# A change to a kernel

A Trainium2 kernel in raw Bass. Each change is traced through the code before it is run; then its result is given, and at the end why.

## The inputs

From the reference program:

~~~python
kernel_name = 'mk_gnn_ffn_d2_gnn_r16_41ebc5'
~~~

The reference program's inputs, by name, type and shape:

~~~text
x: float32 [6250, 256]
src: int32 [100000]
dst: int32 [100000]
edge_weight: float32 [100000]
L0_gnn_weight_l: float32 [256, 256]
L0_gnn_bias_l: float32 [256]
L0_gnn_weight_r: float32 [256, 256]
L0_gnn_bias_r: float32 [256]
L0_ffn_Wr: float32 [256, 8]
L0_ffn_br: float32 [8]
L0_ffn_W1: float32 [8, 256, 256]
L0_ffn_b1: float32 [8, 256]
L0_ffn_g1: float32 [8, 256]
L0_ffn_be1: float32 [8, 256]
L0_ffn_m1: float32 [8, 256]
L0_ffn_v1: float32 [8, 256]
L0_ffn_W2: float32 [8, 256, 256]
L0_ffn_b2: float32 [8, 256]
L0_ffn_g2: float32 [8, 256]
L0_ffn_be2: float32 [8, 256]
L0_ffn_m2: float32 [8, 256]
L0_ffn_v2: float32 [8, 256]
L0_ffn_Wo: float32 [8, 256, 256]
L0_ffn_bo: float32 [8, 256]
L1_gnn_weight: float32 [256, 256]
L1_gnn_bias: float32 [256]
L1_ffn_router_w: float32 [32, 256]
L1_ffn_router_b: float32 [32]
L1_ffn_W1: float32 [32, 256, 64]
L1_ffn_b1: float32 [32, 64]
L1_ffn_W2: float32 [32, 64, 256]
L1_ffn_b2: float32 [32, 256]
~~~

## The kernel

This version passes the check below. Parts that the changes do not touch are left out, as marked.

~~~python
import itertools
import math
from contextlib import ExitStack
import numpy as np
import concourse.bass as bass
from concourse import mybir
F32 = mybir.dt.float32
F32R = mybir.dt.float32r
BF16 = mybir.dt.bfloat16
I32 = mybir.dt.int32
U32 = mybir.dt.uint32
ALU = mybir.AluOpType
ACT = mybir.ActivationFunctionType
AX = mybir.AxisListType
P = 128
N_NODES = 6250
D = 256
F = D // P
# ... lines 19 to 23 left out
GT = 7
GROUPS = 7
# ... lines 26 to 32 stand in the diff
TR = EDGE_TILES // GT
REACH = U
GS = 4
# ... lines 36 to 39 left out
TABLE_ROWS = ROWS + P
NTILES = ROWS // P
NG = -(-NTILES // GS)
# ... lines 43 to 51 left out
LIST = E_PAD + P
SCANS = 7
FARS = 5
# ... lines 55 to 61 stand in the diff
TILES = GROUPS * GT
HALF = 4
# ... lines 64 to 71 left out
def build(nc, x, src, dst, wgt, wl, wr, bl, br, gw, gbr, w1, b1, g1, be1, m1, v1,
          w2, b2, g2, be2, m2, v2, wo, bo, lw, lb, rw, rb, mw1, mb1r, mw2, mb2, out):
    ctx = ExitStack()
    with ctx:
        def sb(name, shape, dt=F32):
            return ctx.enter_context(nc.sbuf_tensor(name, shape, dt))
        taken = []
        def sem(name):
            taken.append(nc.alloc_semaphore(name))
            return taken[-1]
        def fresh():
            nc.clear_and_free_semaphores(list(taken))
            taken.clear()
            nc.all_engine_barrier()
        h_tab = [nc.dram_tensor("h_tab0", (ROWS, D), F32, kind="Internal").ap(),
                 nc.dram_tensor("h_tab1", (ROWS, 2 * D), F32, kind="Internal").ap()]
        acc_tab = [[nc.dram_tensor(f"acc_tab{i}_{u}", (TABLE_ROWS, D), F32, kind="Internal").ap()
                    for u in range(TABLES[i])] for i in range(2)]
# ... lines 90 to 92 left out
        ident = sb("ident", [P, P])
        lower = sb("lower", [P, P])
# ... lines 95 to 101 left out
        apart = sb("apart", [1, 1], I32)
        bank = [ctx.enter_context(nc.psum_tensor(f"bank{i}", [P, 512], F32)) for i in range(8)]
        acc = sb("acc", [P, GT, D])
        part = sb("part", [P, GT, D])
# ... lines 106 to 112 left out
        def wait_apart(eng, semaphore, value):
            eng.wait_ge(semaphore, value)
            eng.sem_inc(s_apart, 1)
        def node_rows(table, g):
            return table[bass.ds(g * (GT * P), GT * P), :].rearrange("(k p) d -> p k d", p=P)
# ... lines 118 to 164 left out
        def ln_vector(dve, g, s, acc=acc, xn=xn):
# ... lines 166 to 775 left out
        def edge_block(layer, gather_f, scatter_f, scatter_rows):
# ... lines 777 to 786 left out
            s_clear = sem(f"{n}_clear")
            with ExitStack() as c2, nc.Block() as block:
                def sb2(name, shape, dt=F32):
                    return c2.enter_context(nc.sbuf_tensor(f"{n}_{name}", shape, dt))
                zeros = sb2("zeros", [P, 2560])
                row = [sb2(f"row{b}", [P, U * P], I32) for b in range(2)]
# ... lines 793 to 798 left out
                parts = h_tab[layer].shape[1] // D
# ... lines 800 to 806 stand in the diff
                    body(0)
                    with eng.Fori(1, EGROUPS // 2) as i:
                        body(i)
                @block.sync
# ... lines 811 to 818 stand in the diff
                        def body(i):
                            for b in range(2):
                                if later(i):
                                    wait_apart(sp, s_count, i * (2 * U) + (b - 1) * U)
                                sp.dma_start(row[b][:, :], scatter_rows[bass.ds((i * 2 + b) * (U * P), U * P)]
                                             .partition_broadcast(P)).then_inc(s_row[b], 16)
                        pairs_of(sp, body)
                @block.vector
                def _(dve):
# ... lines 828 to 862 left out
                def _(pool):
                    with pool.If(pool.value_load(apart[:, :], min_val=0, max_val=1) == 1):
# ... lines 865 to 873 left out
                        def scatter(g, b, u, first=False):
# ... lines 875 to 877 left out
                            nc.gpsimd.indirect_dma_start(
                                tabs[u], bass.IndirectOffsetOnAxis(sidx[b][:, u:u + 1], 0), summed[:, b, u, :],
                                None, bounds_check=TABLE_ROWS - 1, oob_is_err=True,
                                compute_op=ALU.add).then_inc(s_scatter[u], 16)
# ... lines 882 to 888 stand in the diff
                        with pool.Fori(1, EGROUPS // 2) as i:
# ... lines 890 to 900 left out
                def _(pe):
                    with pe.If(pe.value_load(apart[:, :], min_val=0, max_val=1) == 1):
                        def body(i):
                            for b in range(2):
                                g = i * 2 + b
                                for u in range(U):
                                    pe.wait_ge(s_weights, g * U + u + 1)
                                    pe.wait_ge(s_gather[b][u], i * 16 + 16)
                                    if later(i):
                                        pe.wait_ge(s_copy, g * U - 2 * U + u + 1)
                                    for i_part in range(parts):
                                        last = nc.tensor.matmul(bank[b * U + u][:, 0:D], wmat[:, b, u, :],
                                                                got[:, b, u, i_part * D:i_part * D + D],
                                                                start=(i_part == 0), stop=(i_part == parts - 1))
                                    last.then_inc(s_sum, 1)
                        pairs_of(pe, body)
                @block.scalar
                def _(act):
                    with act.If(act.value_load(apart[:, :], min_val=0, max_val=1) == 1):
                        def body(i):
                            for b in range(2):
                                g = i * 2 + b
                                for u in range(U):
                                    act.wait_ge(s_sum, g * U + u + 1)
                                    if later(i):
                                        act.wait_ge(s_scatter[u], g * 16 - 16)
                                    nc.scalar.activation(summed[:, b, u, :], bank[b * U + u][:, 0:D],
                                                         ACT.Copy).then_inc(s_copy, 1)
                        pairs_of(act, body)
        class Tables:
            def __init__(s, n):
# ... lines 932 to 955 stand in the diff
                    with sp.If(sp.value_load(apart[:, :], min_val=0, max_val=1) == 1):
# ... lines 957 to 975 stand in the diff
# ... lines 976 to 980 left out
            s_prod = sem("f_prod")
            s_accin = sem("f_accin")
            s_sum = sem("f_sum")
# ... lines 984 to 1005 left out
            s_xn4 = sem("f_xn4")
# ... lines 1007 to 1012 stand in the diff
            s_wlo = sem("f_wlo")
            s_small = sem("f_small")
# ... lines 1015 to 1024 left out
            gws = sb3("gws", [P, F, EXPERTS0])
            gbs = sb3("gbs", [P, EXPERTS0])
            HI_A, LO_A, HI_B, STACK = 0, 32, 64, 64 + EXPERTS0
# ... lines 1028 to 1034 stand in the diff
            mhi = sb3("mhi", [P, 2, U, D], F32R)
            mlo = sb3("mlo", [P, 2, U, D], F32R)
            hot = sb3("hot", [P, 2, U, 2 * P], F32R)
            stats = sb3("stats", [P, GS, 6])
            stats4 = sb3("stats4", [P, GS, 6])
            mean = sb3("mean", [P, NTILES, 2])
# ... lines 1041 to 1057 left out
            PIECES = [(l, e) for e in range(EXPERTS0) for l in range(3)]
# ... lines 1059 to 1063 left out
            def width(g):
                return WIDTHS[g]
            def tile(g, k):
                return FIRST_TILE[g] + k
            READY = [edges_end(tile(g, width(g) - 1)) for g in range(NG)]
# ... lines 1069 to 1074 left out
            AT = [{begin(n) + d: n for n in range(STEPS)} for d in range(5)]
# ... lines 1076 to 1092 stand in the diff
            USE_AT = {u[0]: i for i, u in enumerate(USES)}
# ... lines 1094 to 1101 stand in the diff
                t, r = divmod(s, U)
# ... lines 1103 to 1109 left out
            def row(g, k):
                return store[g % 3][:, k, :]
            def group_rows(g, a=0, b=None):
                return store[g % 3][:, a:width(g) if b is None else b, :]
            def before(k):
                return (acc[:, 4, :], acc[:, 5, :], acc[:, 6, :], part[:, 6, :])[k]
            def behind(j, w=2):
                return (part, xn)[j][:, 4:4 + w, :]
# ... lines 1118 to 1120 left out
            def pair_of(buf, j, w):
                return buf[:, :, 2 * j * P:(2 * j + w) * P].rearrange("p f (k n) -> p f k n", n=P)
            def turned(w):
                return bank[3][:, 0:w * D].rearrange("p (k f n) -> p f k n", k=w, f=F)
# ... lines 1125 to 1129 left out
            def _(pool):
                nc.gpsimd.iota(iota_i[:, :], pattern=[[1, 2 * P]], base=0, channel_multiplier=0).then_inc(s_iota, 1)
                for s in range(EGROUPS):
                    if s >= RING0:
                        wait_apart(pool, s_mlo, s - RING0 + 1)
                    for u in range(U):
                        nc.gpsimd.indirect_dma_start(
                            got[:, s % RING0, u, :], None, h_tab[0],
                            bass.IndirectOffsetOnAxis(gidx0[:, s * U + u:s * U + u + 1], 0),
                            bounds_check=ROWS - 1, oob_is_err=True).then_inc(s_got[s % RING0], 16)
            @block.sync
            def _(sp):
# ... lines 1142 to 1152 left out
                for l, arrs in enumerate(((b1, g1, be1, m1, v1), (b2, g2, be2, m2, v2))):
                    for a, arr in enumerate(arrs):
                        sp.dma_start(bnp[:, l, a], arr).then_inc(s_small, 16)
# ... lines 1156 to 1162 stand in the diff
                for i in range(NPIECE):
                    piece(i)
                load(2)
                for g in range(NG):
                    if g == NG - 1:
                        wait_apart(sp, s_lo[1], STEPS)
# ... lines 1169 to 1177 stand in the diff
                            sp.dma_start(h_tab[1][tile(g, k) * P:tile(g, k) * P + P, D:2 * D],
                                         before(k)).then_inc(s_hst, 16)
                    if g + 3 < NG:
# ... lines 1181 to 1185 left out
            def _(act):
# ... lines 1187 to 1217 left out
                def read_bank(i):
                    _, what, g, j = USES[i]
                    w = pair_width(g, j)
                    if what == "turn":
# ... lines 1222 to 1226 left out
                        nc.scalar.activation(pair_of(xraw, j, w), turned(w), ACT.Copy).then_inc(s_free, 1)
                    elif what == "gateT":
                        act.wait_ge(s_made, i + 1)
                        n = width(g) * P
# ... lines 1231 to 1245 stand in the diff
                for s in range(SLOTS):
                    if s in AT[2]:
# ... lines 1248 to 1253 stand in the diff
                        relus(0, AT[0][s])
                    if s + 1 in FFN:
                        g = FFN.index(s + 1)
# ... lines 1257 to 1274 left out
                        nc.scalar.activation(scale[:, t:t + w], var[:, t:t + w], ACT.Sqrt).then_inc(s_sd4, 1)
# ... lines 1276 to 1282 stand in the diff
                        act.wait_ge(s_bn, 1)
                        nc.scalar.activation(scl[:, :, :, :], bnt[:, :, :, :], ACT.Sqrt).then_inc(s_bnroot, 1)
                    for i in range(s * PACE, min(s * PACE + PACE, NPIECE)):
# ... lines 1286 to 1289 left out
            def _(pe):
# ... lines 1291 to 1336 left out
                def make_bank(i):
                    _, what, g, j = USES[i]
# ... lines 1339 to 1341 left out
                    if what == "turn":
                        pe.wait_ge(s_xn, tile(g, 2 * j + w))
                        for k in range(w):
                            for f in range(F):
                                last = nc.tensor.transpose(bank[3][:, k * D + f * P:k * D + (f + 1) * P],
# ... lines 1347 to 1353 stand in the diff
                                                        xraw[:, f, k * P:(k + 1) * P], gws[:, f, :],
                                                        start=(f == 0), stop=(f == F - 1))
                    elif what == "gateT":
                        pe.wait_ge(s_gate, 5 * g + 5)
# ... lines 1358 to 1381 stand in the diff
                        layer(0, AT[0][s])
                    if s < EGROUPS:
# ... lines 1384 to 1391 left out
            def _(dve):
# ... lines 1393 to 1461 left out
                def output_bias(i, s):
# ... lines 1463 to 1465 left out
                    added = [OUTS[n + 1] for n in range(g * EXPERTS0, (g + 1) * EXPERTS0) if begin(n) + 4 <= s]
# ... lines 1467 to 1471 left out
                def lower_gates(i):
                    _, _, g, _ = USES[i]
                    n = width(g) * P
                    dve.wait_ge(s_ghi, 2 * g + 2)
# ... lines 1476 to 1489 stand in the diff
                    if s in AT[4]:
                        add_out(AT[4][s], s)
                    if s - 1 in USE_AT and USES[USE_AT[s - 1]][1] == "bias":
                        output_bias(USE_AT[s - 1], s)
                    if s + 1 < EGROUPS:
# ... lines 1495 to 1502 stand in the diff
                        lower_half(0, AT[0][s])
                    if s - 1 in USE_AT and USES[USE_AT[s - 1]][1] == "gateT":
# ... lines 1505 to 1524 left out
                    if s - 1 in READY:
                        g = READY.index(s - 1)
                        t, w = tile(g, 0), width(g)
                        dve.wait_ge(s_sd, g + 1)
# ... lines 1529 to 1535 stand in the diff
                            nc.vector.tensor_scalar(before(k), row(g, k), mean[:, t + k, 0:1], scale[:, t + k:t + k + 1],
                                                    ALU.subtract, ALU.mult).then_inc(s_xn, 1)
# ... lines 1538 to 1556 left out
                    if s in NORM4:
                        g = NORM4.index(s)
                        t, w = tile(g, 0), width(g)
                        dve.wait_ge(s_sd4, g + 1)
# ... lines 1561 to 1568 stand in the diff
                        t, w = tile(g, 0), width(g)
                        dve.wait_ge(s_xn4, t + w)
# ... lines 1571 to 1577 stand in the diff
                    if s == 3:
                        dve.wait_ge(s_bos, 5)
                        nc.vector.tensor_tensor(bos[HI_B:HI_B + EXPERTS0, :], braw,
                                                bos[HI_A:HI_A + EXPERTS0, :].bitcast(F32), ALU.subtract).then_inc(s_bos, 1)
# ... lines 1582 to 1598 left out
                    for i in range(s * PACE, min(s * PACE + PACE, NPIECE)):
                        l, e = PIECES[i]
                        dve.wait_ge(s_whi, i + 1)
                        nc.vector.tensor_tensor(wlo[l][:, e], raw[i % 3], whi[l][:, e].bitcast(F32),
                                                ALU.subtract).then_inc(s_wlo, 1)
# ... lines 1604 to 1610 stand in the diff
            s_got = [sem(f"n1_got{r}") for r in range(RING)]
# ... lines 1612 to 1615 left out
            s_prod = sem("n1_prod")
            s_accin = sem("n1_accin")
            s_sum = sem("n1_sum")
            s_stats = sem("n1_stats")
            s_aggr = sem("n1_aggr")
            s_var = sem("n1_var")
# ... lines 1622 to 1627 stand in the diff
# ... lines 1628 to 1631 left out
            s_oht = sem("n1_oht")
# ... lines 1633 to 1645 left out
            def lent(shape):
                n = math.prod(shape)
                flat = list_cols[:, lent_to[0]:lent_to[0] + n]
                lent_to[0] += n
                return flat if len(shape) == 1 else flat.rearrange("p (a b) -> p a b", b=shape[1])
# ... lines 1651 to 1679 left out
            mf = sb4("n1_mf", [P, 1])
            oh = sb4("n1_oh", [P, 2, EXPERTS1])
# ... lines 1682 to 1687 stand in the diff
            iota_f = lent([2 * P])
# ... lines 1689 to 1697 left out
            PIECES = [(w1h[:, :, w1_at[i]:w1_at[i + 1]], w1l[:, :, w1_at[i]:w1_at[i + 1]],
# ... lines 1699 to 1707 left out
# ... lines 1708 to 1714 stand in the diff
            def edges_end(t):
                return min(t * U + U + 1, EGROUPS)
            def tile_at(s, lag):
                t, r = divmod(s - lag - U, U)
                return t if r == 0 and 0 <= t < NTILES else None
            def step_at(s):
                return s - FIRST if 0 <= s - FIRST < NG * PAIRS else None
            def width(g):
                return WIDTHS[g]
            def window_of(s):
# ... lines 1725 to 1734 stand in the diff
                return (t + GS - WIDTHS[0]) // GS
            def row_group(g):
                return xn if g % 3 == 2 else rows[:, g % 3 * GS:g % 3 * GS + GS, :]
            def row(t):
                g = group_of(t)
                return row_group(g)[:, t - FIRST_TILE[g], :]
# ... lines 1741 to 1744 left out
            def _(pool):
                nc.gpsimd.iota(iota_i[:, :], pattern=[[0, 2], [1, P]], base=0, channel_multiplier=0).then_inc(s_node, 1)
                window_bases(node_i[:, :], s_node)
                pool.wait_ge(s_gidx, 1)
                for s in range(EGROUPS):
                    if s == RING:
                        nc.gpsimd.iota(io_i[:, :], pattern=[[1, EXPERTS1]], base=0, channel_multiplier=0).then_inc(s_sel, 1)
                        v = sel_f[0:EXPERTS1, :].rearrange("e (x h) -> e x h", h=HID1)
                        pool.wait_ge(s_fill, 1)
                        nc.gpsimd.affine_select(out=v, in_=v, compare_op=ALU.not_equal, fill=0.0, base=0,
                                                pattern=[[-1, EXPERTS1], [0, HID1]], channel_multiplier=1).then_inc(s_sel, 1)
                    if s >= RING:
                        wait_apart(pool, s_prod, s - RING + 1)
                    for u in range(U):
                        nc.gpsimd.indirect_dma_start(
                            got[:, s % RING, u, :], None, h_tab[1],
                            bass.IndirectOffsetOnAxis(gidx[:, s * U + u:s * U + u + 1], 0),
                            bounds_check=ROWS - 1, oob_is_err=True).then_inc(s_got[s % RING], 16)
            @block.sync
            def _(sp):
# ... lines 1765 to 1768 left out
                for g in range(NG + 2):
                    if g < NG:
                        if g:
                            wait_apart(sp, s_accin, g * 16)
                        if g == 2:
                            wait_apart(sp, s_wsplit, len(WEIGHT_SLOTS))
                        if g >= 3:
# ... lines 1776 to 1781 stand in the diff
# ... lines 1782 to 1792 left out
                sp.wait_ge(s_st, 16 * NG)
            @block.scalar
            def _(act):
                act.wait_ge(s_keep, 1)
# ... lines 1797 to 1802 stand in the diff
# ... lines 1803 to 1830 left out
                    if s in WEIGHT_SLOTS:
# ... lines 1832 to 1836 left out
                        upper, _, raw, _ = PIECES[LOAD_ORDER[i]]
                        nc.scalar.activation(upper, raw, ACT.Copy).then_inc(s_wup, 1)
            @block.tensor
            def _(pe):
                def edges(s):
# ... lines 1842 to 1848 stand in the diff
                        w_h, w_l = hot_h[:, s % HOTS, u, :], hot_l[:, s % HOTS, u, :]
# ... lines 1850 to 1892 left out
                for s in range(SLOTS):
# ... lines 1894 to 1899 left out
                    if n is not None:
                        if n == 0:
# ... lines 1902 to 1907 stand in the diff
                        pe.wait_ge(s_xt, 2 * t)
# ... lines 1909 to 1912 left out
                    t = tile_at(s, AT_LOG)
                    if t is not None:
                        pe.wait_ge(s_wt, 112)
                        pe.wait_ge(s_xt, 2 * t + 1)
                        pe.wait_ge(s_oht, t)
                        for f in range(F):
                            last = nc.tensor.matmul(bank[3][:, 0:EXPERTS1], xnt[:, f, :], rws[:, f, :],
                                                    start=(f == 0), stop=(f == F - 1))
                        last.then_inc(s_log, 1)
                    t = tile_at(s, AT_MASK)
# ... lines 1923 to 1928 stand in the diff
# ... lines 1929 to 1931 left out
                nc.vector.tensor_tensor(rel_n[:, :], dst_f[:, :], node_i[:, :], ALU.subtract).then_inc(s_node, 1)
# ... lines 1933 to 1953 left out
# ... lines 1954 to 1959 stand in the diff
# ... lines 1960 to 1966 left out
                    if n is not None:
# ... lines 1968 to 1971 left out
# ... lines 1972 to 1989 stand in the diff
                        dve.wait_ge(s_aggr, t + 1)
                        nc.vector.tensor_scalar(var[:, t:t + 1], mean[:, t, 1:2], LN_EPS, None, ALU.add).then_inc(s_var, 1)
# ... lines 1992 to 2056 left out
def kernel(x, src, dst, edge_weight, L0_gnn_weight_l, L0_gnn_bias_l, L0_gnn_weight_r, L0_gnn_bias_r,
# ... lines 2058 to 2088 left out
    for name, a in zip(INS, arrays):
        a = np.ascontiguousarray(a)
        feeds[f"in_{name}"] = a
        args.append(nc.dram_tensor(f"in_{name}", a.shape, mybir.dt.from_np(a.dtype), kind="ExternalInput").ap())
# ... lines 2093 to 2096 left out
~~~

## The check

Each version is built for the chip and then run in the instruction-level simulator with its race detector on. The run must end, and the outputs must be finite and agree with the reference within bounds. A version can fail by a data race, a semaphore race, a deadlock, NaN or inf, wrong values, a read of memory that it has not written, or a refusal by the build. The simulator fills memory that was never written with NaN and refuses most reads of bytes that still belong to an earlier tile.

## Change 1, to the kernel above

~~~diff
--- before.py
+++ after.py
@@ -26,7 +26,7 @@
 ROWS = GROUPS * GT * P
 W4 = 4 * P
 U = 4
-TABLES = (U, U)
+TABLES = (U, U + 1)
 EDGE_TILES = 784
 E_PAD = EDGE_TILES * P
 EGROUPS = EDGE_TILES // U
@@ -55,7 +55,7 @@
 WIN_TILES = 2 * U
 WINDOWS = (EDGE_TILES - 2 * U) // WIN_TILES + 2
 HALF_NODES = P // 2
-HOTS = 4
+HOTS = 3
 EARLY = 3
 SHARES = ((2, 2, 2, 1, 2, 2, 3),) * 5 + ((1,) * GT,) + ((0,) * GT,) * (GROUPS - 6)
 SORTED = tuple(itertools.accumulate(itertools.chain(*SHARES), initial=EARLY * SB))
@@ -800,7 +800,8 @@
                 got = sb2("got", [P, 2, U, parts * D])
                 summed = sb2("summed", [P, 2, U, D])
                 h = h_tab[layer]
-                tabs = acc_tab[layer]
+                tabs = acc_tab[layer][-U:]
+                filled = TABLES[layer] - U
                 def later(i):
                     return not isinstance(i, int)
                 def pairs_of(eng, body):
@@ -811,8 +812,9 @@
                 def _(sp):
                     with sp.If(sp.value_load(apart[:, :], min_val=0, max_val=1) == 1):
                         sp.wait_ge(s_zero, 1)
-                        sp.dma_start(tabs[0][ROWS:TABLE_ROWS, :], zeros[:, 0:D]).then_inc(s_clear, 16)
-                        for u in range(1, U):
+                        if not filled:
+                            sp.dma_start(tabs[0][ROWS:TABLE_ROWS, :], zeros[:, 0:D]).then_inc(s_clear, 16)
+                        for u in range(0 if filled else 1, U):
                             flat = tabs[u].rearrange("(p r) d -> p (r d)", p=P)
                             for c in range(5):
                                 sp.dma_start(flat[:, c * 2560:(c + 1) * 2560], zeros[:, :]).then_inc(s_clear, 16)
@@ -882,7 +884,7 @@
                         nc.gpsimd.memset(zeros[:, :], 0.0).then_inc(s_zero, 1)
                         for u in range(U):
                             gather(0, 0, u)
-                        pool.wait_ge(s_clear, 16 * (1 + 5 * (U - 1)))
+                        pool.wait_ge(s_clear, 16 * (5 * U if filled else 1 + 5 * (U - 1)))
                         for u in range(U):
                             gather(0, 1, u)
                             scatter(0, 0, u, first=True)
@@ -932,24 +934,25 @@
                 s.load = sem(f"{n}_tload")
                 s.used = sem(f"{n}_tused")
         def tables_load(sp, g, s, layer, acc_free):
-            n = TABLES[layer]
+            n = U
+            tabs = acc_tab[layer][-U:]
             acc_free()
-            sp.dma_start(acc[:, :, :], node_rows(acc_tab[layer][0], g)).then_inc(s.load, 16)
+            sp.dma_start(acc[:, :, :], node_rows(tabs[0], g)).then_inc(s.load, 16)
             for u in range(1, n):
                 wait_apart(sp, s.load, g * (16 * n) + 16 * u)
                 wait_apart(sp, s.used, g * (n - 1) + u - 1)
-                sp.dma_start(part[:, :, :], node_rows(acc_tab[layer][u], g)).then_inc(s.load, 16)
-        def tables_add(dve, g, s, layer):
-            n = TABLES[layer]
+                sp.dma_start(part[:, :, :], node_rows(tabs[u], g)).then_inc(s.load, 16)
+        def tables_add(dve, g, s):
+            n = U
             for u in range(1, n):
                 dve.wait_ge(s.load, g * (16 * n) + 16 * u + 16)
                 if u > 1:
                     dve.wait_ge(s.used, g * (n - 1) + u - 1)
                 nc.vector.tensor_tensor(acc[:, :, :], acc[:, :, :], part[:, :, :], ALU.add).then_inc(s.used, 1)
             dve.wait_ge(s.used, g * (n - 1) + n - 1)
-        def sum_tables(layer):
-            tb = Tables(f"t{layer}")
-            s_back = sem(f"t{layer}_back")
+        def sum_tables():
+            tb = Tables("t0")
+            s_back = sem("t0_back")
             with nc.Block() as block:
                 @block.sync
                 def _(sp):
@@ -957,19 +960,80 @@
                         with sp.Fori(0, GROUPS) as g:
                             def acc_free():
                                 wait_apart(sp, s_back, g * 16)
-                            tables_load(sp, g, tb, layer, acc_free)
+                            tables_load(sp, g, tb, 0, acc_free)
                             wait_apart(sp, tb.used, g * (U - 1) + U - 1)
-                            sp.dma_start(node_rows(acc_tab[layer][0], g), acc[:, :, :]).then_inc(s_back, 16)
+                            sp.dma_start(node_rows(acc_tab[0][0], g), acc[:, :, :]).then_inc(s_back, 16)
                         sp.wait_ge(s_back, 16 * GROUPS)
                 @block.vector
                 def _(dve):
                     with dve.If(dve.value_load(apart[:, :], min_val=0, max_val=1) == 1):
                         with dve.Fori(0, GROUPS) as g:
-                            tables_add(dve, g, tb, layer)
+                            tables_add(dve, g, tb)
+            fresh()
+        def sum_products():
+            tb = Tables("t1")
+            s_back = sem("t1_back")
+            s_lw = sem("t1_lw")
+            s_base = sem("t1_base")
+            s_turn = sem("t1_turn")
+            s_turned = sem("t1_turned")
+            s_prod = sem("t1_prod")
+            s_done = sem("t1_done")
+            with ExitStack() as c5, nc.Block() as block:
+                lws = c5.enter_context(nc.sbuf_tensor("t1_lws", [P, F, D], F32))
+                turned = c5.enter_context(nc.sbuf_tensor("t1_turned_rows", [P, GT, D], F32))
+                @block.sync
+                def _(sp):
+                    with sp.If(sp.value_load(apart[:, :], min_val=0, max_val=1) == 1):
+                        sp.dma_start(lws[:, :, :], lw.rearrange("(f p) d -> p f d", p=P)).then_inc(s_lw, 16)
+                        with sp.Fori(0, GROUPS) as g:
+                            def acc_free():
+                                wait_apart(sp, s_back, g * 16)
+                            tables_load(sp, g, tb, 1, acc_free)
+                            wait_apart(sp, tb.used, g * (U - 1) + U - 1)
+                            sp.dma_start(part[:, :, :], node_rows(acc_tab[1][0], g)).then_inc(s_base, 16)
+                            wait_apart(sp, s_done, g * GT + GT)
+                            sp.dma_start(node_rows(acc_tab[1][0], g), acc[:, :, :]).then_inc(s_back, 16)
+                        sp.wait_ge(s_back, 16 * GROUPS)
+                @block.vector
+                def _(dve):
+                    with dve.If(dve.value_load(apart[:, :], min_val=0, max_val=1) == 1):
+                        with dve.Fori(0, GROUPS) as g:
+                            tables_add(dve, g, tb)
+                            dve.wait_ge(s_base, g * 16 + 16)
+                            for k in range(GT):
+                                dve.wait_ge(s_prod, g * GT + k + 1)
+                                nc.vector.tensor_tensor(acc[:, k, :], bank[2 + k % 2][:, 0:D], part[:, k, :],
+                                                        ALU.add).then_inc(s_done, 1)
+                @block.tensor
+                def _(pe):
+                    with pe.If(pe.value_load(apart[:, :], min_val=0, max_val=1) == 1):
+                        pe.wait_ge(s_lw, 16)
+                        with pe.Fori(0, GROUPS) as g:
+                            pe.wait_ge(tb.used, g * (U - 1) + U - 1)
+                            for k in range(GT):
+                                for f in range(F):
+                                    last = nc.tensor.transpose(bank[k % 2][:, f * P:(f + 1) * P],
+                                                               acc[:, k, f * P:(f + 1) * P], ident[:, :])
+                                last.then_inc(s_turn, 1)
+                                pe.wait_ge(s_turned, g * GT + k + 1)
+                                if k >= 2:
+                                    pe.wait_ge(s_done, g * GT + k - 1)
+                                for f in range(F):
+                                    last = nc.tensor.matmul(bank[2 + k % 2][:, 0:D], turned[:, k, f * P:(f + 1) * P],
+                                                            lws[:, f, :], start=(f == 0), stop=(f == F - 1))
+                                last.then_inc(s_prod, 1)
+                @block.scalar
+                def _(act):
+                    with act.If(act.value_load(apart[:, :], min_val=0, max_val=1) == 1):
+                        with act.Fori(0, GROUPS) as g:
+                            for k in range(GT):
+                                act.wait_ge(s_turn, g * GT + k + 1)
+                                nc.scalar.activation(turned[:, k, :], bank[k % 2][:, 0:D], ACT.Copy).then_inc(s_turned, 1)
             fresh()
         edge_block(0, dst_f, src_f, src)
         fresh()
-        sum_tables(0)
+        sum_tables()
         with ExitStack() as c3, nc.Block() as block:
             def sb3(name, shape, dt=F32):
                 return c3.enter_context(nc.sbuf_tensor(f"f_{name}", shape, dt))
@@ -1007,6 +1071,7 @@
             s_base = sem("f_base")
             s_bst = sem("f_bst")
             s_upper = sem("f_upper")
+            s_lower = sem("f_lower")
             s_hst = sem("f_hst")
             s_wraw = [sem(f"f_wraw{b}") for b in range(3)]
             s_whi = sem("f_whi")
@@ -1028,7 +1093,6 @@
             bos = sb3("bos", [STACK, D], F32R)
             s_bos = sem("f_bos")
             s_ghi = sem("f_ghi")
-            lws = sb3("lws", [P, F, D])
             lbs = sb3("lbs", [P, D])
             iota_f = xn[:, 6, :]
             got = sb3("got", [P, RING0, U, D])
@@ -1076,17 +1140,16 @@
             DONE = [FFN[g] + 2 * EXPERTS0 + 2 for g in range(NG)]
             NORM4 = [DONE[g] + (1 if g == NG - 1 else 2) for g in range(NG)]
             BASE = [DONE[g] + (1 if g == NG - 1 else 6) for g in range(NG)]
+            UPPER = [n + 1 for n in NORM4]
+            LOWER = [NORM4[g] + (1 if g == NG - 1 else 2) for g in range(NG)]
             SLOTS = DONE[-1] + 6
             OUTS = [sum(width(m // EXPERTS0) for m in range(n)) for n in range(STEPS + 1)]
             USES = []
             for g in range(NG):
                 pairs = range((width(g) + 1) // 2)
-                last = g == NG - 1
                 for j in pairs:
                     USES.append((READY[g] + 2 + j, "turn", g, j))
                     USES.append((READY[g] + (9, 15)[j], "bias", g, j))
-                    USES.append((DONE[g] + (2 if last else 3) + 2 * j, "turn4", g, j))
-                    USES.append((DONE[g] + (3 if last else 4) + 2 * j, "prod", g, j))
                 USES.append((READY[g] + 4, "logit", g, 0))
                 USES.append((READY[g] + 7, "gateT", g, 0))
             USES.sort()
@@ -1094,8 +1157,7 @@
             USE_NO = {u[1:]: i for i, u in enumerate(USES)}
             assert len(USE_AT) == len(USES)
             SLOTS = max(SLOTS, USES[-1][0] + 2)
-            PRODS = [i for i, u in enumerate(USES) if u[1] == "prod"]
-            assert all(not READY[g] + 1 <= USES[i][0] + 1 <= READY[g] + 5 for g in range(NG) for i in PRODS)
+            assert all(NORM4[h] > READY[g] + 4 or LOWER[h] < READY[g] + 1 for g in range(NG) for h in range(NG))
             def pair_width(g, j):
                 return min(2, width(g) - 2 * j)
             def node_tiles(s):
@@ -1156,7 +1218,6 @@
                 sp.dma_start(gws[:, :, :], gw.rearrange("(f p) e -> p f e", p=P)).then_inc(s_small, 16)
                 sp.dma_start(gbs[:, :], gbr.partition_broadcast(P)).then_inc(s_small, 16)
                 sp.dma_start(braw, bo).then_inc(s_small, 16)
-                sp.dma_start(lws[:, :, :], lw.rearrange("(f p) d -> p f d", p=P)).then_inc(s_small, 16)
                 sp.dma_start(lbs[:, :], lb.partition_broadcast(P)).then_inc(s_small, 16)
                 load(0)
                 load(1)
@@ -1169,9 +1230,9 @@
                         sp.dma_start(edge_cols[:, :], edge_tab).then_inc(s_again, 16)
                     wait_apart(sp, s_base, g + 1)
                     sp.dma_start(tile_rows(acc_tab[1][0], g), group_rows(g)).then_inc(s_bst, 16)
+                    wait_apart(sp, s_lower, g + 1)
                     for j in range((width(g) + 1) // 2):
                         w = pair_width(g, j)
-                        wait_apart(sp, s_free, USE_NO["prod", g, j] + 1)
                         sp.dma_start(tile_rows(h_tab[1][:, 0:D], g, 2 * j, 2 * j + w),
                                      behind(j, w)).then_inc(s_hst, 16)
                         for k in range(2 * j, 2 * j + w):
@@ -1231,15 +1292,10 @@
                         for at in (HI_A, HI_B):
                             nc.scalar.activation(gateT[at:at + EXPERTS0, 0:n], bank[3][0:EXPERTS0, 0:n],
                                                  ACT.Copy).then_inc(s_ghi, 1)
-                    elif what == "turn4":
-                        act.wait_ge(s_made, i + 1)
-                        act.wait_ge(s_wlo, NPIECE)
-                        nc.scalar.activation(pair_of(x4, 0, w), turned(w), ACT.Copy).then_inc(s_free, 1)
-                    elif what == "prod":
-                        act.wait_ge(s_made, i + 1)
-                        nc.scalar.activation(behind(j, w).bitcast(F32R),
-                                             bank[3][:, 0:w * D].rearrange("p (k d) -> p k d", d=D),
-                                             ACT.Copy).then_inc(s_upper, 1)
+                def upper_rows(g):
+                    for k in range(width(g)):
+                        act.wait_ge(s_xn4, tile(g, k) + 1)
+                        nc.scalar.activation(behind(k // 2)[:, k % 2, :].bitcast(F32R), before(k), ACT.Copy).then_inc(s_upper, 1)
                 for s in range(AHEAD):
                     weigh(s)
                     upper_messages(s)
@@ -1248,6 +1304,8 @@
                         relus(1, AT[2][s])
                     if s - 1 in USE_AT:
                         read_bank(USE_AT[s - 1])
+                    if s in UPPER:
+                        upper_rows(UPPER.index(s))
                     if s + AHEAD < EGROUPS:
                         weigh(s + AHEAD)
                     if s in AT[0]:
@@ -1276,7 +1334,7 @@
                     if s + AHEAD < EGROUPS:
                         upper_messages(s + AHEAD)
                     if s == 1:
-                        act.wait_ge(s_small, 240)
+                        act.wait_ge(s_small, 224)
                         act.wait_ge(s_bos, 3)
                         for at in (HI_A, LO_A):
                             nc.scalar.activation(bos[at:at + EXPERTS0, :], braw, ACT.Copy).then_inc(s_bos, 1)
@@ -1347,7 +1405,7 @@
                                                            before(2 * j + k)[:, f * P:(f + 1) * P], ident[:, :])
                     elif what == "logit":
                         if g == 0:
-                            pe.wait_ge(s_small, 240)
+                            pe.wait_ge(s_small, 224)
                         for k in range(width(g)):
                             for f in range(F):
                                 last = nc.tensor.matmul(bank[3][:, k * EXPERTS0:(k + 1) * EXPERTS0],
@@ -1358,24 +1416,13 @@
                         for k in range(width(g)):
                             last = nc.tensor.transpose(bank[3][0:EXPERTS0, k * P:(k + 1) * P], gate[:, g % 2, k, :],
                                                        ident[:, :])
-                    elif what == "bias":
+                    else:
                         if g == 0:
                             pe.wait_ge(s_bos, 6)
                         for k in range(w):
                             last = nc.tensor.matmul(bank[3][:, k * D:(k + 1) * D],
                                                     gateT[:, (2 * j + k) * P:(2 * j + k + 1) * P], bos[:, :],
                                                     start=True, stop=True)
-                    elif what == "turn4":
-                        pe.wait_ge(s_xn4, tile(g, 2 * j + w))
-                        for k in range(w):
-                            for f in range(F):
-                                last = nc.tensor.transpose(bank[3][:, k * D + f * P:k * D + (f + 1) * P],
-                                                           behind(j)[:, k, f * P:(f + 1) * P], ident[:, :])
-                    else:
-                        for k in range(w):
-                            for f in range(F):
-                                last = nc.tensor.matmul(bank[3][:, k * D:(k + 1) * D], x4[:, f, k * P:(k + 1) * P],
-                                                        lws[:, f, :], start=(f == 0), stop=(f == F - 1))
                     last.then_inc(s_made, 1)
                 for s in range(SLOTS):
                     if s in AT[0]:
@@ -1476,14 +1523,12 @@
                     nc.vector.tensor_tensor(gateT[LO_A:LO_A + EXPERTS0, 0:n], bank[3][0:EXPERTS0, 0:n],
                                             gateT[HI_A:HI_A + EXPERTS0, 0:n].bitcast(F32),
                                             ALU.subtract).then_inc(s_free, 1)
-                def lower_product(i):
-                    _, _, g, j = USES[i]
-                    w = pair_width(g, j)
-                    dve.wait_ge(s_upper, PRODS.index(i) + 1)
-                    for k in range(w):
-                        last = nc.vector.tensor_tensor(before(2 * j + k).bitcast(F32R), bank[3][:, k * D:(k + 1) * D],
-                                                       behind(j, w)[:, k, :], ALU.subtract)
-                    last.then_inc(s_free, 1)
+                def lower_rows(g):
+                    for k in range(width(g)):
+                        dve.wait_ge(s_upper, tile(g, k) + 1)
+                        last = nc.vector.tensor_tensor(before(k).bitcast(F32R), before(k), behind(k // 2)[:, k % 2, :],
+                                                       ALU.subtract)
+                    last.then_inc(s_lower, 1)
                 one_hot(0)
                 lower_messages(0)
                 for s in range(SLOTS):
@@ -1495,8 +1540,8 @@
                         one_hot(s + 1)
                     if s in AT[2]:
                         lower_half(1, AT[2][s])
-                    if s - 1 in USE_AT and USES[USE_AT[s - 1]][1] == "prod":
-                        lower_product(USE_AT[s - 1])
+                    if s in LOWER:
+                        lower_rows(LOWER.index(s))
                     if s + 1 < EGROUPS:
                         lower_messages(s + 1)
                     if s in AT[0]:
@@ -1529,7 +1574,7 @@
                         newton(t, w, s_newton, 5 * g)
                         if g:
                             dve.wait_ge(s_made, USE_NO["turn", g - 1, (width(g - 1) - 1) // 2] + 1)
-                        split = [h for h in range(NG) if USES[USE_NO["prod", h, (width(h) - 1) // 2]][0] + 1 <= s]
+                        split = [h for h in range(NG) if LOWER[h] <= s]
                         if split:
                             dve.wait_ge(s_hst, 16 * HSTORES[split[-1] + 1])
                         for k in range(w):
@@ -1561,8 +1606,10 @@
                         newton(t, w, s_newton4, 5 * g)
                         if g:
                             dve.wait_ge(s_hst, 16 * HSTORES[g])
+                        turns = [h for h in range(NG) if READY[h] + 1 <= s]
+                        dve.wait_ge(s_made, USE_NO["turn", turns[-1], (width(turns[-1]) - 1) // 2] + 1)
                         for k in range(w):
-                            nc.vector.tensor_scalar(behind(k // 2)[:, k % 2, :], row(g, k), mean[:, t + k, 0:1],
+                            nc.vector.tensor_scalar(before(k), row(g, k), mean[:, t + k, 0:1],
                                                     scale[:, t + k:t + k + 1], ALU.subtract, ALU.mult).then_inc(s_xn4, 1)
                     if s in BASE:
                         g = BASE.index(s)
@@ -1571,7 +1618,7 @@
                         nc.vector.tensor_tensor(group_rows(g), group_rows(g),
                                                 lbs[:, :].unsqueeze(1).broadcast_to([P, w, D]), ALU.add).then_inc(s_base, 1)
                     if s == 1:
-                        dve.wait_ge(s_small, 240)
+                        dve.wait_ge(s_small, 224)
                         nc.vector.tensor_scalar(bnt[:, :, :, :], bnp[:, :, 4], BN_EPS, None, ALU.add).then_inc(s_bn, 1)
                         for blank in (bos[:, :], gateT[:, 0:D], gateT[:, D:2 * D]):
                             nc.vector.tensor_scalar(blank, iota_f[0:STACK, :], 0.0, None, ALU.mult).then_inc(s_bos, 1)
@@ -1604,7 +1651,7 @@
         fresh()
         edge_block(1, src_f, dst_f, dst)
         fresh()
-        sum_tables(1)
+        sum_products()
         with ExitStack() as c4, nc.Block() as block:
             def sb4(name, shape, dt=F32):
                 return c4.enter_context(nc.sbuf_tensor(name, shape, dt))
@@ -1622,6 +1669,12 @@
             s_sd = sem("n1_sd")
             s_newton = sem("n1_newton")
             s_xn = sem("n1_xn")
+            s_half = sem("n1_half")
+            s_lw = sem("n1_lw")
+            s_aturn = sem("n1_aturn")
+            s_aturned = sem("n1_aturned")
+            s_aprod = sem("n1_aprod")
+            s_row = sem("n1_row")
             s_tr = sem("n1_tr")
             s_xt = sem("n1_xt")
             s_xsplit = sem("n1_xsplit")
@@ -1682,6 +1735,9 @@
             hrh = sb4("n1_hrh", [P, 2, W4], F32R)
             hrl = sb4("n1_hrl", [P, 2, W4], F32R)
             s_rl = sem("n1_rl")
+            lws = sb4("n1_lws", [P, F, D])
+            agg = sb4("n1_agg", [P, 2, D])
+            aggt = lent([F, P])
             gidx = src_f[:, :].bitcast(I32)
             node_i = stage[:, 0:EDGE_TILES].bitcast(I32)
             iota_i = stage[:, EDGE_TILES:EDGE_TILES + 2 * P].bitcast(I32)
@@ -1708,7 +1764,7 @@
             LOAD_ORDER = (0, 1, 2, 5, 3, 4)
             fill = flat[2][0:LO_ROW + 1, 2 * W4:3 * W4]
             b2s = flat[2][0:EXPERTS1, 3 * W4:3 * W4 + D]
-            AT_SUM, AT_NORM, AT_TURN, AT_LOG, AT_PICK, AT_MASK, AT_FFN = 1, 2, 3, 4, 5, 6, 7
+            AT_AGG, AT_PROD, AT_SUM, AT_NORM, AT_TURN, AT_LOG, AT_PICK, AT_MASK, AT_FFN = range(1, 10)
             RELU, OUTPUT = 1, 2
             FIRST = WIDTHS[0] * U + AT_FFN
             SLOTS = FIRST + NG * PAIRS + OUTPUT + 1
@@ -1725,10 +1781,15 @@
                 return (s + 1) // 2
             def window_bank(m):
                 return bank[6 + m % 2][:, 0:D]
-            def window_parts(m):
+            def halves(m):
                 t, odd = divmod(m, 2)
-                parts = ((t, 0, P),) if odd else ((t - 1, HALF_NODES, P), (t, 0, HALF_NODES))
-                return [(q, a, b) for q, a, b in parts if 0 <= q < NTILES]
+                lower, upper = (0, HALF_NODES), (HALF_NODES, P)
+                copied, added = ((t, upper), (t, lower)) if odd else ((t, lower), (t - 1, upper))
+                return copied if copied[0] < NTILES else None, added if added[0] >= 0 else None
+            def turned_sums():
+                return bank[3][:, D:2 * D]
+            def sum_product():
+                return bank[2][:, D:2 * D]
             def out_tile(k):
                 return bank[4 + k // 2][:, (k % 2) * D:(k % 2) * D + D]
             def group_of(t):
@@ -1776,6 +1837,7 @@
                             wait_apart(sp, s_st, (g - 2) * 16)
                         sp.dma_start(group_rows(g), tile_rows(acc_tab[1][0], g)).then_inc(s_accin, 16)
                     if g == 0:
+                        sp.dma_start(lws[:, :, :], lw.rearrange("(f p) d -> p f d", p=P)).then_inc(s_lw, 16)
                         for i in LOAD_ORDER[:4]:
                             sp.dma_start(PIECES[i][2], PIECES[i][3]).then_inc(s_wt, 16)
                         sp.dma_start(b2s[:, :], mb2).then_inc(s_wt, 16)
@@ -1797,6 +1859,20 @@
                 act.wait_ge(s_node, 6)
                 nc.scalar.activation(wgt_h[:, :], wgt_f[:, :], ACT.Copy).then_inc(s_wgt, 1)
                 for s in range(SLOTS):
+                    if s % 2 == 1 and s < EGROUPS:
+                        m = (s - 1) // 2
+                        t, (a, b) = halves(m)[0]
+                        act.wait_ge(s_prod, s)
+                        if t >= 2:
+                            act.wait_ge(s_aturn, t - 1)
+                        nc.scalar.activation(agg[a:b, t % 2, :], window_bank(m)[a:b, :], ACT.Copy).then_inc(s_half, 1)
+                    t = tile_at(s, AT_AGG + 1)
+                    if t is not None:
+                        act.wait_ge(s_aturn, t + 1)
+                        if t:
+                            act.wait_ge(s_aprod, t)
+                        nc.scalar.activation(aggt[:, :, :], turned_sums().rearrange("p (f n) -> p f n", f=F),
+                                             ACT.Copy).then_inc(s_aturned, 1)
                     n = step_at(s - RELU)
                     if n is not None:
                         g, q = divmod(n, PAIRS)
@@ -1842,7 +1918,9 @@
                     m = window_of(s)
                     opens, closes = s == 0 or s % 2 == 1, s % 2 == 0 or s == EGROUPS - 1
                     if opens and m >= 2:
-                        pe.wait_ge(s_sum, m - 1)
+                        pe.wait_ge(s_half, m - 1)
+                    if opens and m >= 3:
+                        pe.wait_ge(s_sum, m - 2)
                     pe.wait_ge(s_got[s % RING], (s // RING + 1) * (16 * U))
                     pe.wait_ge(s_hot, s + 1)
                     for u in range(U):
@@ -1902,6 +1980,17 @@
                             pe.wait_ge(s_selc, 7)
                             pe.wait_ge(s_wsplit, 6)
                         hidden(n)
+                    t = tile_at(s, AT_PROD)
+                    if t is not None:
+                        if t == 0:
+                            pe.wait_ge(s_lw, 16)
+                        else:
+                            pe.wait_ge(s_row, t)
+                        pe.wait_ge(s_aturned, t + 1)
+                        for f in range(F):
+                            last = nc.tensor.matmul(sum_product(), aggt[:, f, :], lws[:, f, :],
+                                                    start=(f == 0), stop=(f == F - 1))
+                        last.then_inc(s_aprod, 1)
                     t = tile_at(s, AT_TURN)
                     if t is not None:
                         pe.wait_ge(s_xn, t + 1)
@@ -1923,6 +2012,15 @@
                     if t is not None:
                         pe.wait_ge(s_oh, t + 1)
                         nc.tensor.transpose(bank[3][0:EXPERTS1, P:2 * P], oh[:, t % 2, :], ident[:, :]).then_inc(s_ohtr, 1)
+                    t = tile_at(s, AT_AGG)
+                    if t is not None:
+                        pe.wait_ge(s_sum, 2 * t + 2)
+                        if t:
+                            pe.wait_ge(s_aturned, t)
+                        for f in range(F):
+                            last = nc.tensor.transpose(turned_sums()[:, f * P:(f + 1) * P],
+                                                       agg[:, t % 2, f * P:(f + 1) * P], ident[:, :])
+                        last.then_inc(s_aturn, 1)
             @block.vector
             def _(dve):
                 nc.vector.tensor_copy(gidx, src_f[:, :]).then_inc(s_gidx, 1)
@@ -1954,6 +2052,13 @@
                 for s in range(HOTS - 1):
                     one_hot(s)
                 for s in range(SLOTS):
+                    m = (s - 1) // 2
+                    if s % 2 == 1 and 1 <= m < WINDOWS:
+                        t, (a, b) = halves(m)[1]
+                        dve.wait_ge(s_prod, min(s, EGROUPS))
+                        dve.wait_ge(s_half, m)
+                        nc.vector.tensor_tensor(agg[a:b, t % 2, :], window_bank(m)[a:b, :], agg[a:b, t % 2, :],
+                                                ALU.add).then_inc(s_sum, 1)
                     n = step_at(s - OUTPUT - 1)
                     if n is not None and n % PAIRS == PAIRS - 1:
                         g = n // PAIRS
@@ -1972,18 +2077,12 @@
                         nc.vector.scalar_tensor_tensor(hrl[:, n % 2, 0:w], bank[n % 2][:, 0:w], 0.0,
                                                        hrh[:, n % 2, 0:w].bitcast(F32),
                                                        ALU.max, ALU.subtract).then_inc(s_rl, 1)
-                    if s % 2 == 1 and s <= EGROUPS + 1:
-                        m = (s - 1) // 2
-                        dve.wait_ge(s_prod, min(s, EGROUPS))
-                        if m:
-                            dve.wait_ge(s_sum, m)
-                        for q, a, b in window_parts(m):
-                            dve.wait_ge(s_accin, group_of(q) * 16 + 16)
-                            last = nc.vector.tensor_tensor(row(q)[a:b, :], window_bank(m)[a:b, :], row(q)[a:b, :], ALU.add)
-                        last.then_inc(s_sum, 1)
                     t = tile_at(s, AT_SUM)
                     if t is not None:
-                        dve.wait_ge(s_sum, 2 * t + 3)
+                        dve.wait_ge(s_aprod, t + 1)
+                        dve.wait_ge(s_accin, group_of(t) * 16 + 16)
+                        nc.vector.tensor_tensor(row(t), sum_product(), row(t), ALU.add).then_inc(s_row, 1)
+                        dve.wait_ge(s_row, t + 1)
                         nc.vector.bn_stats(stats[:, t % 2, :], row(t)).then_inc(s_stats, 1)
                         dve.wait_ge(s_stats, t + 1)
                         nc.vector.bn_aggr(mean[:, t, :], stats[:, t % 2, :]).then_inc(s_aggr, 1)
~~~

### Trace

**Step 1. Hunks in order.**
- `TABLES = (U, U + 1)`: five layer-1 tables. `HOTS` goes from 4 to 3.
- `edge_block`: `tabs = acc_tab[layer][-U:]`, `filled`, the `s_clear` count.
- `tables_load`, `tables_add`, `sum_tables()` use `n = U`. New `sum_products()`: `lws`, `turned`, banks 0 to 3, `t1_*` semaphores.
- First fused block: "turn4", "prod" and `lws` removed, `s_small` 240 to 224. New `UPPER`, `LOWER`, `upper_rows`, `lower_rows`, `s_lower`. The NORM4 output moves to `before(k)`.
- `n1` block: new `lws`, `agg`, `aggt = lent([F, P])`, `halves`, `turned_sums` (bank 3, columns 256 to 511), `sum_product` (bank 2, columns 256 to 511), six semaphores. The `AT_*` lags are renumbered.

**Step 2. Clears.** With `filled = 1`, four tables get five DMAs each, 20 in all, and the wait is `16 * 5 * U` = 320. A table has 6400 rows of 256, or 12800 floats per partition, which is 5 × 2560. Layer 0 keeps 1 + 15 DMAs, and the counts agree.

**Step 3. `sum_products`.**
- The base load into `part` follows `tb.used` ≥ 3g+3, the last add that reads `part`.
- The next group's load waits `s_back`, and the store behind it waits `s_done` ≥ 7g+7.
- `bank[k % 2]` was last copied for k−2. PE waited `s_turned` ≥ 7g+k during trip k−1, which covers that copy.
- `bank[2 + k % 2]` is guarded by `s_done` ≥ 7g+k−1. Across groups `tb.used` chains through `s_back`.
- DVE writes `acc[:, k]` after `s_prod`, which follows the transposes of k through `s_turn` and `s_turned`.

No fault here.

**Step 4. First fused block, counts.**
- One small DMA is removed: 240 − 16 = 224 at all three printed waits.
- `s_upper` now rises once per tile, and `lower_rows` waits `tile(g, k) + 1`.
- NORM4 writes `before(k)` after `s_made` of the latest "turn" and after `s_hst` ≥ `16 * HSTORES[g]`.
- `upper_rows` writes `behind` after `s_xn4`, so after those stores.
- For the last group `LOWER` equals `UPPER`, and ACT depends only on the earlier NORM4, so no cycle forms.
- The slot numbers in the new assert need `FFN` and `edges_end` of that block, which are left out.

**Step 5. `halves`.** `WINDOWS` = (784 − 8) // 8 + 2 = 99, so m runs 0 to 98, and NTILES = 49.
- ACT copies for odd s < 196, m = 0 to 97. The largest is tile 48, upper half, so `halves(m)[0]` is never None.
- DVE adds for m = 1 to 98. m = 98 gives (48, upper), valid.
- `s_half` after copy m is m+1. `s_sum` after add m is m.

**Step 6. `agg` data.** Window 2t copies the lower half of tile t and window 2t+1 adds to it. Window 2t+1 copies the upper half and window 2t+2 adds to it. `dve.wait_ge(s_half, m)` covers copy m−1, which wrote the bytes being added to. The transposes wait `s_sum` ≥ 2t+2, and t = 48 needs 98, which is reached. Reuse of slot `t % 2` waits `s_aturn` ≥ t−1, the transposes of tile t−2. That closes `agg`.

**Step 7. Window bank reuse by PE.** Opening m waits `s_half` ≥ m−1 (copy m−2) and `s_sum` ≥ m−2 (add m−2). Both readers of that bank are covered, including m = 2, where window 0 has no add.

**Step 8. Do ACT and DVE read one window bank together?** Take m = 1, slot s = 3.
- ACT: `act.wait_ge(s_prod, 3)`, then it reads `bank[7][64:128, 0:256]`.
- DVE: `s_prod` ≥ 3 and `s_half` ≥ 1, then it reads `bank[7][0:64, 0:256]`.

`s_half` ≥ 1 is copy 0, not copy 1, so nothing orders the two reads. The Trainium skill, "PSUM — Partial Sum Buffer", states that two engines collide on the same bank and 32-partition quadrant, reads included, and that different quadrants of one bank ran clean. ACT holds quadrants 2 and 3 and DVE holds 0 and 1, swapped for even m. This pair is legal.

**Step 9. Bank 3, new transposes against older readers.** Per tile t the lags are AGG 1, PROD 2, LOG 6, PICK 7, MASK 8. Tile t at lag L sits in slot 4t+4+L.
- AGG transposes of tile t: slot 4t+5. ACT copy to `aggt`: slot 4t+6.
- LOG matmul of tile t−1 into `bank[3][:, 0:EXPERTS1]`: slot 4(t−1)+4+6 = 4t+6.

In slot 4t+6 PE issues the AT_PROD block first, with `pe.wait_ge(s_aturned, t + 1)`. The LOG matmul comes later in the slot, so it follows ACT's read of `turned_sums()`. This pair is ordered.

**Step 10. Bank 3, the mask transpose.** The MASK transpose of tile t−1 writes `bank[3][0:EXPERTS1, P:2 * P]` in slot 4t+8, and `s_ohtr` lets a consumer read it. The AGG transposes of tile t+1 come in slot 4t+9 and write bank 3 on all 128 partitions, quadrant 0 included. Their printed waits are:
- `s_sum` ≥ 2t+4: the add of m = 2t+4, at s = 4t+9, placed first in DVE's slot.
- `s_aturned` ≥ t+1: ACT's copy in slot 4t+6.

Neither is `s_oht`, which LOG waits on for the same purpose (`pe.wait_ge(s_oht, t)`).
- If DVE reads the mask in slot 4t+8, the `s_sum` wait comes later in its queue, so an order is plausible.
- If ACT reads it in slot 4t+8 or 4t+9, no printed wait covers it.

The reader's lines are left out. Slot 4t+9 also holds TURN of tile t (4t+4+5), which waits `s_xt` ≥ 2t. That block precedes AGG, but its bank and the `s_xt` increments are left out as well.

**Step 11. Bank 2.** `sum_product()` is written in slot 4t+6 after `s_row` ≥ t and read by DVE in slot 4t+7. `hidden` uses banks 0 and 1, outputs use 4 and 5, windows use 6 and 7. If columns 0 to 255 of bank 2 serve TURN, that use falls in slot 4t+9 after `s_xn`, which chains through DVE's `s_row` wait. The next PROD in slot 4t+10 then meets that tile's reader of bank 2. The printed PROD waits are `s_row` and `s_aturned` only. The `s_xt` ≥ 2t+1 wait of LOG stands after PROD in the same slot. The `aggt` copy is at the head of ACT's slot, so it follows only ACT reads from earlier slots. The turn's bank and readers are left out.

**Step 12. Remaining places.**
- `HOTS = 3` enters by name in `s % HOTS` and `range(HOTS - 1)`. The reuse wait is left out.
- `lws` and `agg` add 2 KiB each per partition, and the total cannot be formed.
- `aggt` takes 256 more columns of `list_cols`, whose bound is left out. ACT writes it before PE reads it.

**Step 13. Weighing.** No printed line gives a fault on every schedule, and the counts in steps 2 to 7 agree. The two new half-bank uses in steps 10 and 11 share banks with older traffic and carry no printed wait on the older readers, so a bank conflict is the leading possible fault. Even so, the placement of the new blocks (add and copy first in their slots, AGG last on PE) gives chains that can cover both. The riskiest new access is the AGG transpose into bank 3, whose printed guards are `pe.wait_ge(s_sum, 2 * t + 2)` and `pe.wait_ge(s_aturned, t)`. The forecast is a narrow pass, with a data race next.

Verdict before the run: it passes the check (chance of passing: 52 in 100).

### Result

The version failed with a data race.

~~~text
PsumBankConflict: PSUM bank conflict (core 0): PE WRITE(bank2) and the earlier Activation READ(bank2) both use PSUM bank 2, partitions 0-31, and nothing orders them: the earlier instruction is Activation instruction #2740 and engine PE is only synchronized with Activation instructions through #2738.
Prior Instruction I-29937 : ACT Activation out=[dt.float32r@n1_xnh_set:[[2048, 128], [512, 2], [1, 128]]] in=[dt.float32@bank2_set:[[512, 128], [1, 256]], 0, 1, 0] func=ActivationFunctionType.Copy  update:S[n1_xt]++1
Current Instruction I-31682 :  PE Matmult wait:S[n1_aturned]>=2 out=[dt.float32@bank2_set+256:[[512, 128], [1, 256]]] in=[dt.float32@n1_lws_set:[[512, 128], [1, 256]], dt.float32@list_cols_set+853:[[1568, 128], [1, 128]]] start_tensor_calc=True stop_tensor_calc=False tile_size=(128, 128) tile_position=(0, 0) 
~~~

## Trying a fix

Step 11 found it: PE's product of tile 1 (`s_aturned` >= 2) writes bank2+256 while Activation #2740 still reads bank2 for tile 0; PE knows #2738. `s_xt` >= 2t must guard PROD. Step 10's bank 3 gap needs `s_oht` >= t-1.

~~~diff
--- before.py
+++ after.py
@@ -1988,4 +1988,5 @@
                             pe.wait_ge(s_row, t)
                         pe.wait_ge(s_aturned, t + 1)
+                        pe.wait_ge(s_xt, 2 * t)
                         for f in range(F):
                             last = nc.tensor.matmul(sum_product(), aggt[:, f, :], lws[:, f, :],
@@ -2018,4 +2019,6 @@
                         if t:
                             pe.wait_ge(s_aturned, t)
+                        if t >= 2:
+                            pe.wait_ge(s_oht, t - 1)
                         for f in range(F):
                             last = nc.tensor.transpose(turned_sums()[:, f * P:(f + 1) * P],
~~~

The `s_xt` count is the one TURN of tile t already uses, and LOG waits 2t - 1 in the same slot, so a cycle is unlikely. The `s_oht` wait assumes one increment per tile and a reader no later than the AGG slot. A Vector read of bank 2 for the lower half of the previous tile would remain uncovered, and the SBUF total is unknown. A pass is somewhat more likely than not. Chance of passing: 62 in 100.

The patched version passed the check.

The run confirms that `s_xt` ≥ 2t orders PROD behind the reported read, a cure; the patched version was not run on a chip. It gives up PROD's overlap with the previous tile's bank 2 copies. The cause says that step 10's gap "needs `s_oht` >= t-1"; that guesses at a left-out reader, and no run tested that hunk alone, so its need is unproven.

## Why change 1 failed

The rule that decides the case is in the Trainium skill, "PSUM — Partial Sum Buffer": two engines that access one bank and quadrant at the same time collide, even on disjoint columns. Before the change the writer of bank 2 was likely TURN alone, guarded by `pe.wait_ge(s_xt, 2 * t)`.

On a chip an overlap raises `PSUM_COLLISION` and can give the reader wrong data (not run).

The trace in hindsight. Step 11 described this pair: "The next PROD in slot 4t+10 then meets that tile's reader of bank 2. The printed PROD waits are `s_row` and `s_aturned` only." Step 13 then dropped it: "the placement of the new blocks ... gives chains that can cover both". That was assumed, and step 11 had found no such chain for bank 2.

The reader's lines are left out, but the printed code narrowed the case. A turned tile takes F × P = 256 columns, and `sum_product()` avoids columns 0 to 255 of bank 2. TURN waits `s_xt` ≥ 2t, and PROD had no `s_xt` wait. The `aggt` copy stands near the head of ACT's slot, so `s_aturned` covers no ACT read later in that slot.

Step 13 also named the bank 3 transpose as the riskiest access, while the message names bank 2. The patched version adds a wait there too, but no run shows whether that pair conflicted. The counts of steps 2 to 9 hold on recount.

To carry over. When a change puts a new matmul output in the free columns of a PSUM bank already in use, check that the new writer is ordered, by its own wait or through a chain, against the other engines' accesses to the same quadrants of that bank. A wait on an instruction earlier in the reader's queue does not cover a later read.
